# A change to a kernel

A Trainium2 kernel in raw Bass. Each change is traced through the code before it is run; then its result is given, and at the end why.

## The inputs

From the reference program:

~~~python
kernel_name = 'mk_seq_postln_d1_jaxref_r4_2717a1'
~~~

The reference program's inputs, by name, type and shape:

~~~text
L0_attn_x: float32 [16, 1024, 256]
L0_attn_Wq: float32 [256, 256]
L0_attn_bq: float32 [256]
L0_attn_Wk: float32 [256, 256]
L0_attn_bk: float32 [256]
L0_attn_Wv: float32 [256, 256]
L0_attn_bv: float32 [256]
L0_attn_Wo: float32 [256, 256]
L0_attn_bo: float32 [256]
L0_ffn_W1: float32 [1024, 256]
L0_ffn_b1: float32 [1024]
L0_ffn_W2: float32 [256, 1024]
L0_ffn_b2: float32 [256]
~~~

## The kernel

This version passes the check below. Parts that the changes do not touch are left out, as marked.

~~~python
import numpy as np
import concourse.bass as bass
from concourse import mybir
from contextlib import ExitStack
B, S, D = 16, 1024, 256
H, HD = 16, 16
F = 1024
P = 128
G = 4
HG = H // G
TQ = S // G
TL = TQ // P
TT = S // P
KC = D // P
FT = F // P
QH = 2
NQ = S // QH
STEPS = QH * TT
VW = HD + 1
PARTS = 2
TERMS = 3
ROWS = TERMS * HD
# ... lines 23 to 28 stand in the diff
EPS = 1e-5
Q_SCALE = HD ** -0.5
# ... lines 31 to 37 stand in the diff
RECIP_AT = (13, 1)
FIRST_NORM = {(2, 1): "stats 0", (2, 3): "stats 1", (3, 1): "moments 0"}
SECOND_NORM = {(0, 0): "sum 0", (0, 1): "sum 1", (0, 2): "stats 0", (0, 3): "stats 1", (1, 1): "moments 0"}
# ... lines 41 to 49 left out
    for at, table in zip(projected(b, g), PROJ_JOBS):
        if step in table:
            return "proj", at, table[step]
    if tail and step in TAIL_JOBS:
# ... lines 54 to 60 left out
    before = 4 * (STEPS - MAX_AHEAD)
# ... lines 62 to 66 left out
    at = (n + 4 * MAX_AHEAD) % (4 * STEPS)
    return b + (g + ahead) // G, (g + ahead) % G, [(at, at)]
def in_first_unit():
    before = 4 * (STEPS - MAX_AHEAD)
    parts, at = [], 0
    for n in range(before):
        p = n // 4 * 2 + n % 2
        tiles = []
# ... lines 75 to 77 left out
        parts.append(tiles)
    return parts
FIRST_TILES = in_first_unit()
def tile_of(n):
# ... lines 82 to 88 stand in the diff
        for step in END_STEPS.split(", "):
            kind, name = step.strip().split(" ", 1)
            at = quarter if kind == "new" else quarter - 1
            if 0 <= at < G:
                yield kind, at, name
def wait_used(engine, semaphore, count):
    if count > 0:
        engine.wait_ge(semaphore, count)
def build(nc, x, xt, wqk, bqk, wv, bvc, wo, bo, w1, b1, w2, b2, rope, ident, out):
# ... lines 98 to 102 left out
    AX = mybir.AxisListType
# ... lines 104 to 108 left out
    with ExitStack() as ctx:
        def sb(name, shape, dt=fp32):
            return ctx.enter_context(nc.sbuf_tensor(name, shape, dt))
        def pb(name, shape):
            return ctx.enter_context(nc.psum_tensor(name, shape, fp32))
        def sem(name):
            return ctx.enter_context(nc.semaphore(name))
        id_sb = sb("id_sb", [P, P])
        ones = sb("ones", [P, P])
        wqk_r = [sb(f"wqk_r{i}", [P, KC, 2, 2, P], fp32r) for i in range(2)]
        bqk_sb = sb("bqk_sb", [P, 2, 2])
        wv_r = [sb(f"wv_r{i}", [P, KC, D], fp32r) for i in range(2)]
        wo_sb = sb("wo_sb", [P, KC, D])
        w1_sb = sb("w1_sb", [P, KC, F], fp32r)
        w2_sb = sb("w2_sb", [P, FT, D], fp32r)
        b1_sb = sb("b1_sb", [P, FT])
        bvc_sb = sb("bvc_sb", [P, KC])
        bo_sb = sb("bo_sb", [P, D])
# ... lines 127 to 129 left out
        asum = sb("asum", [P, 2])
        thr = sb("thr", [P, 2, 2])
        xt_sb = sb("xt_sb", [P, KC, TQ])
        xt_r = [sb(f"xt_r{i}", [P, KC, TQ], fp32r) for i in range(2)]
        ev_sb = sb("ev_sb", [P, 2, TQ])
        od_sb = sb("od_sb", [P, 2, TQ])
# ... lines 136 to 139 left out
        v_st = sb("v_st", [P, G, TL, HG, VW])
        qa = [sb(f"qa{i}", [P, HALF, S], fp32r) for i in range(RING)]
        ka = [sb(f"ka{i}", [P, HALF, S], fp32r) for i in range(RING)]
        v_sb = [sb(f"v_sb{i}", [P, TT, HG, VW]) for i in range(2)]
# ... lines 144 to 150 stand in the diff
        den = sb("den", [P, H * TQ // P])
        rden = sb("rden", [P, H * TQ // P])
        att_t = sb("att_t", [P, KC, TQ])
        xn = sb("xn", [P, TL, D])
# ... lines 155 to 160 left out
        h1 = sb("h1", [P, TL, D])
        h1b = sb("h1b", [P, TL, D])
        h1_t = [sb(f"h1_t{i}", [P, KC * TQ], fp32r) for i in range(2)]
        hid = [sb(f"hid{i}", [P, 2, TQ]) for i in range(2)]
        hid_r = [sb(f"hid_r{i}", [P, FT, TQ], fp32r) for i in range(2)]
        y2 = sb("y2", [P, TL, D])
        st2 = sb("st2", [P, TL, 6])
        mv2 = sb("mv2", [P, TL, 2])
        ve2 = sb("ve2", [P, TL])
# ... lines 170 to 181 stand in the diff
            o_loaded den_loaded recip_done rd_stored rd_loaded att_done t3_ready t3_taken y_done stats_done moments_done
            var_done rstd_done h1_centred h1_done t4_ready t4_taken f_ready f_taken hid_high hid_low t4_high t6_ready t6_taken
            xn_loaded xb_done h1b_done y2_done stats2_done moments2_done var2_done rstd2_done centred res_done out_stored""".split()
        s = {n: sem(n) for n in names}
        qk_loaded = [sem(f"qk_loaded{i}") for i in range(RING)]
        v_loaded = [sem(f"v_loaded{i}") for i in range(2)]
        at_stored = [sem(f"at_stored{i}") for i in range(QH)]
        def upto(b, g, each, n):
            return b * (G * each) + (g * each + n)
        block = ctx.enter_context(nc.Block())
        QK_DMAS = 2 * 2 * TERMS
        def slot_of(b, g):
            return (b * G + g) % RING
        def loads_of(b, g):
            return ((b * G + g) // RING + 1) * 16 * QK_DMAS
# ... lines 197 to 209 stand in the diff
            cos, sin = table_of(g)
            wait_used(wait, s["roped"], upto(b, g, 2, 0))
            wait_used(wait, s["parts_done"], upto(b, g, 1, 0))
            wait.wait_ge(s["even_taken"], upto(b, g, 1, 1))
            engine.tensor_tensor(rot[:, :, 0, :], ev_sb[:, :, :], cos, ALU.mult).then_inc(s["products"], 1)
            engine.tensor_tensor(rot[:, :, 1, :], ev_sb[:, :, :], sin, ALU.mult).then_inc(s["products"], 1)
        def rotate_odd(wait, engine, b, g):
            tt = engine.tensor_tensor
            cos, sin = table_of(g)
            wait.wait_ge(s["odd_taken"], upto(b, g, 1, 1))
            tt(os_[:, :, :], od_sb[:, :, :], sin, ALU.mult).then_inc(s["products"], 1)
            tt(oc[:, :, :], od_sb[:, :, :], cos, ALU.mult).then_inc(s["products"], 1)
            wait.wait_ge(s["products"], upto(b, g, 4, 4))
# ... lines 223 to 225 left out
            tt(rot[:, :, 0, :], rot[:, :, 0, :], os_[:, :, :], ALU.subtract).then_inc(s["roped"], 1)
            tt(rot[:, :, 1, :], rot[:, :, 1, :], oc[:, :, :], ALU.add).then_inc(s["roped"], 1)
        def split(wait, engine, b, g):
            tt = engine.tensor_tensor
            wait.wait_ge(s["roped"], upto(b, g, 2, 2))
            tt(parts[:, :, :, 1, :], rot[:, :, :, :], parts[:, :, :, 0, :], ALU.subtract).then_inc(s["parts_done"], 1)
        @block.sync
        def _(sp):
            def proj_in(b, g):
                wait_used(sp, s["xt_low"], upto(b, g, 1, 0))
                sp.dma_start(xt_sb[:, :, :], xt[b].rearrange("(c p) t -> p c t", p=P)[:, :, g * TQ:(g + 1) * TQ]
                             ).then_inc(s["xt_loaded"], 16)
            def proj_out(b, g):
                sp.wait_ge(s["v_taken"], upto(b, g, 1, 1))
# ... lines 240 to 242 left out
                for i in range(2):
                    sp.dma_start(
                        qk_d[b, i].rearrange("(p e) a t -> p (e a) t", e=2)[:, :, g * TQ:(g + 1) * TQ],
                        parts[:, i].rearrange("p e a t -> p (e a) t").bitcast(fp32)).then_inc(s["parts_stored"], 16)
            def load_qk(b, g):
# ... lines 248 to 254 stand in the diff
                        for n, a in enumerate(order):
                            base = half * UPPER + n * HD
                            sp.dma_start(ring[slot_of(b, g)][base:base + HD, :, :].bitcast(fp32), rows[half, a]
                                         ).then_inc(qk_loaded[slot_of(b, g)], 16)
            def load_v(b, g):
# ... lines 260 to 266 stand in the diff
                    base = half * UPPER + ROWS
                    sp.dma_start(qa[slot_of(b, g)][base:base + MROWS, :, :].rearrange("p h t -> p (h t)").bitcast(fp32),
                                 m_d[b, g][:, half * HALF * S:(half + 1) * HALF * S]).then_inc(s["m_loaded"], 16)
            def store_attention(b, g, qh):
                sp.wait_ge(s["o_taken"], upto(b, g, QH, qh + 1))
                sp.dma_start(at_d[b, g, :, qh * NQ:(qh + 1) * NQ], at_st[qh][:, :]).then_inc(at_stored[qh], 16)
# ... lines 273 to 276 left out
            def attention_in(b, g):
                heads = at_d[b].rearrange("g (j c) s -> (g j) c s", c=P // HG)[:, :, g * TQ:(g + 1) * TQ]
                sp.wait_ge(at_stored[g // QH], upto(b, G, 16, 0))
                sp.dma_start(den[:, :], heads[:, HD, :].rearrange("h (t c) -> h t c", c=H * TQ // P)).then_inc(s["den_loaded"], 16)
                wait_used(sp, s["att_done"], upto(b, g, 1, 0))
                for c in range(KC):
                    sp.dma_start(ao[:, c, :], heads[c * H // KC:(c + 1) * H // KC, 0:HD, :]).then_inc(s["o_loaded"], 16)
                sp.wait_ge(s["recip_done"], upto(b, g, 1, 1))
                sp.dma_start(rd_d[b, g].rearrange("h (t c) -> (h t) c", c=H * TQ // P), rden[:, :]).then_inc(s["rd_stored"], 16)
# ... lines 286 to 293 left out
            def unit(b, g, tail, last, first, tail_before):
                proj = projected(b, g)
# ... lines 296 to 339 left out
            sp.wait_ge(s["rows_set"], 2 * RING)
# ... lines 341 to 356 left out
                if g > 0:
                    tail_out(B - 1, g - 1)
            tail_out(B - 1, G - 1)
# ... lines 360 to 430 stand in the diff
                    if at == 0:
                        pe.wait_ge(qk_loaded[slot_of(b, g)], loads_of(b, g))
                    pe.wait_ge(s["s1_taken"], upto(b, g, NS1, at - 1))
# ... lines 434 to 465 stand in the diff
                    last = nc.tensor.matmul(ob[32 * j:32 * j + VW, :], v_sb[g % 2][:, tt, j, :], prob[st_ % 2][:, j, :],
                                            start=(tt == 0), stop=(tt == TT - 1))
                last.then_inc(s["pv_done"], 1)
            def weigh_before(b, g, st_, first):
                if st_ > 0:
# ... lines 471 to 519 stand in the diff
            batch(1)
            for b in range(2, B - 2):
                batch(b)
# ... lines 523 to 542 stand in the diff
                wait_used(act, at_stored[qh], upto(b, g, 16, 0))
                nc.scalar.activation(at_st[qh][:, :], ob[:, :], ACT.Copy).then_inc(s["o_taken"], 1)
            def split_x(b, g):
                act.wait_ge(s["xt_loaded"], upto(b, g, 16, 16))
                wait_used(act, s["v_ready"], upto(b, g, 1, 0))
                nc.scalar.activation(xt_r[0][:, :, :], xt_sb[:, :, :], ACT.Copy).then_inc(s["xt_high"], 1)
            def proj_job(b, g, name):
                if name == "v":
                    act.wait_ge(s["v_ready"], upto(b, g, 1, 1))
                    wait_used(act, s["v_stored"], upto(b, g, 16, 0))
# ... lines 553 to 559 stand in the diff
                full = ("even", "odd")[eo]
# ... lines 561 to 581 stand in the diff
                for g in range(G):
                    for st_ in range(STEPS):
                        exps(b, g, st_, 0)
                        if st_ == TT + 1:
# ... lines 586 to 596 stand in the diff
                        if st_ == SPLIT_STEP:
                            for at in projected_next(b, g):
                                split_x(*at)
            act.wait_ge(s["weights_loaded"], 48)
            for w, raw in ((wqk_r, wqk_raw), (wv_r, wv_raw)):
                high = w[0][:, :, :, :, :].rearrange("p c i e m -> p (c i e m)") if w is wqk_r else (
                    w[0][:, :, :].rearrange("p c f -> p (c f)"))
                nc.scalar.activation(high, raw, ACT.Copy).then_inc(s["weights_high"], 1)
            nc.scalar.activation(bqk_sb[:, 0, :], bqk_sb[:, 0, :], ACT.Copy, scale=Q_SCALE).then_inc(s["bias_scaled"], 1)
            split_x(0, 0)
            act.wait_ge(s["ones_set"], 1)
            act.wait_ge(s["bias_scaled"], 1)
            for g in range(G):
# ... lines 610 to 612 left out
                if g < 2:
                    act.wait_ge(s[("w1_loaded", "w2_loaded")[g]], 16)
                    nc.scalar.activation(hid_r[g][:, :, :].rearrange("p f t -> p (f t)"),
                                         prob[g][:, :, :].rearrange("p h q -> p (h q)"),
                                         ACT.Abs, accum_out=asum[:, g:g + 1]).then_inc(s["abs_summed"], 1)
# ... lines 618 to 629 left out
        def _(dve):
            def maximum(b, g, tiles):
                for at, n in tiles:
                    j, qt, kh = tile_of(n)
                    if at == 0:
                        wait_used(dve, s["max_done"], upto(b, g, 1, 0))
                    dve.wait_ge(s["s1_ready"], upto(b, g, NS1, at + 1))
                    nc.vector.reduce_max(mxp[:, kh, j * TT + qt:j * TT + qt + 1], ms[at % 2][:, :], AX.X
                                         ).then_inc(s["s1_taken"], 1)
# ... lines 639 to 654 stand in the diff
                    dve.wait_ge(s["stats" + tag], upto(b, g, TL, tl))
                nc.vector.bn_stats(stats[:, tl, :], src[:, tl, :]).then_inc(s["stats" + tag], 1)
            def moments_of(b, g, stats, moments, var, tag):
                nc.vector.bn_aggr(moments[:, 0, :], stats[:, 0, :]).then_inc(s["moments" + tag], 1)
                dve.wait_ge(s["moments" + tag], upto(b, g, TL, 1))
                dve.wait_ge(s["stats" + tag], upto(b, g, TL, 2))
                nc.vector.tensor_scalar(var[:, 0:1], moments[:, 0, 1:2], EPS, None, ALU.add).then_inc(s["var" + tag], 1)
                nc.vector.bn_aggr(moments[:, 1, :], stats[:, 1, :]).then_inc(s["moments" + tag], 1)
# ... lines 663 to 679 stand in the diff
                    return
                kind, tl = step.split()[0], int(step.split()[-1])
                if kind == "sum":
                    wait_used(dve, s["h1_done"], upto(b, g, 1, 0))
# ... lines 684 to 688 left out
            def second_norm(b, g, step, end=False):
                if step is None:
                    return
# ... lines 692 to 698 stand in the diff
                    moments_of(b, g, st2, mv2, ve2, "2_done")
            def batch(b, tail=True, last=False, tail_before=True):
                for g in range(G):
                    nxt = not (last and g == G - 1)
                    before = b - 1 + (g - 1) // G, (g - 1) % G
                    for st_ in range(STEPS):
                        for part in range(4):
# ... lines 706 to 710 left out
                            if tail:
                                first_norm(b - 1, g, FIRST_NORM.get((st_, part)))
                            if nxt and (st_, part) == LOW_MAXIMA_AT:
                                take_low_maxima(b + (g + 1) // G, (g + 1) % G)
# ... lines 715 to 721 stand in the diff
                                elif name == "t4":
                                    take_low_parts(*at)
                                elif name == "t3":
                                    first_norm(*at, "sum 0")
                                    first_norm(*at, "sum 1")
            nc.vector.memset(ob[:, :], 0.0).then_inc(s["ob_zero"], 1)
            nc.vector.memset(v_st[:, :, :, :, :].rearrange("p g t h c -> p (g t h c)"), 1.0)
            nc.vector.memset(ones[:, :], 1.0).then_inc(s["ones_set"], 1)
            for n, (w, raw) in enumerate(((wqk_r, wqk_raw), (wv_r, wv_raw))):
# ... lines 731 to 733 left out
                nc.vector.tensor_tensor(low, raw, high, ALU.subtract).then_inc(s["weights_low"], 1)
            dve.wait_ge(s["ones_set"], 1)
            dve.wait_ge(s["rope_loaded"], 16)
            for g in range(G):
                rotate_even(dve, nc.vector, 0, g)
# ... lines 739 to 745 stand in the diff
            dve.wait_ge(s["thr_half"], 2)
            nc.vector.tensor_scalar(thr[:, 1, :], thr[:, 0, :], -1.0, None, ALU.mult).then_inc(s["thresholds_set"], 1)
            dve.wait_ge(s["thresholds_set"], 1)
            for i, w in enumerate((w1_sb, w2_sb)):
                raw = prob[i][:, :, :].rearrange("p h q -> p (h q)")
                below = hid_r[0][:, :, :].rearrange("p f t -> p (f t)")
                if i:
                    dve.wait_ge(s["ternary_done"], i)
                nc.vector.tensor_scalar(below, raw, thr[:, 1, i:i + 1], None, ALU.is_lt).then_inc(s["signs_done"], 1)
# ... lines 755 to 771 stand in the diff
            batch(1, tail_before=False)
            for b in range(2, B - 2):
# ... lines 774 to 789 left out
        def _(pool):
            def add_bias(b, g, src_done, n, src, bias, dst, used, done):
                pool.wait_ge(s[src_done], n)
                wait_used(pool, s[used], upto(b, g, TL, 0))
                for tl in range(TL):
                    last = nc.gpsimd.tensor_tensor(dst[:, tl, :], src[:, tl, :], bias[:, :], ALU.add)
# ... lines 796 to 818 left out
                nc.gpsimd.tensor_tensor(att_t[:, :, :], ao[:, :, :], ar[:, :, :], ALU.mult).then_inc(s["att_done"], 1)
# ... lines 820 to 837 left out
            def unit(b, g, tail, tail_before):
                proj = projected(b, g)
# ... lines 840 to 901 left out
    one = np.float32(1.0)
# ... lines 903 to 908 left out
def kernel(**inputs):
# ... lines 910 to 935 left out
    args = [nc.dram_tensor(n, v.shape, mybir.dt.from_np(v.dtype), kind="ExternalInput").ap() for n, v in arrays.items()]
    args.append(nc.dram_tensor("out", (B, S, D), mybir.dt.float32, kind="ExternalOutput").ap())
# ... lines 938 to 940 left out
~~~

## The check

Each version is built for the chip and then run in the instruction-level simulator with its race detector on. The run must end, and the outputs must be finite and agree with the reference within bounds. A version can fail by a data race, a semaphore race, a deadlock, NaN or inf, wrong values, a read of memory that it has not written, or a refusal by the build. The simulator fills memory that was never written with NaN and refuses most reads of bytes that still belong to an earlier tile. The race detector takes semaphore waits and drains, with what follows from them, as order. Queue order serves between TensorE's matmuls and transposes, except in the row-tile case below; on another engine it does not order a compute instruction's write after an earlier compute instruction's read, whatever the distance. It also counts as data races, when nothing orders them, two engines on one PSUM bank and 32-partition quadrant, reads included; two matmuls from different row tiles of one tiling mode into one bank and quadrant; and two Pool instructions in which different Q7 cores both read or both write the same 16 partitions, the cores being counted from each operand's start partition. A wait on an engine's compute instruction covers its earlier compute instructions. Most reads of SBUF or PSUM bytes last written under another tensor's name are refused, padding included.

## Change 1, to the kernel above

~~~diff
--- before.py
+++ after.py
@@ -23,6 +23,7 @@
 MROWS = 2
 UPPER = P // 2
 RING = 3
+SC_BANKS = 3
 HALF = HG // 2
 Q_PARTS = [0, 0, 1]
 K_PARTS = [0, 1, 0]
@@ -31,7 +32,7 @@
 NS1 = HG * TT * 2
 MAX_AHEAD = 8
 PROJ_JOBS = [{2: "e", 3: "o", 4: "v"}, {10: "e", 11: "o", 12: "v"}]
-TAIL_JOBS = {1: "t3", 6: "t4", 7: "f0", 9: "f1", 10: "f2", 11: "f3", 13: "g0", 15: "g1"}
+TAIL_JOBS = {1: "t3", 6: "t4", 7: "f0", 9: "f1", 10: "f2", 11: "f3", 12: "g0", 13: "g1", 14: "g2", 15: "g3"}
 MX_STEP = 8
 SPLIT_STEP = 13
 SECOND_SPLIT_STEP = 6
@@ -82,7 +83,7 @@
     k, upper = n // 4, n % 4 < 2
     return HALF * upper + k // TT, k % TT, n % 2
 END_STEPS = """new recip 0, new t3, old f0, new sum 0, old f1, new sum 1, new stats 0, old f2, new stats 1, new moments 0, old f3,
-               old g0, old g1, new t4, after sum 0, after sum 1, after stats 0, after stats 1,
+               old g0, old g1, old g2, old g3, new t4, after sum 0, after sum 1, after stats 0, after stats 1,
                after moments 0""".replace("\n", " ")
 def end_steps():
     for quarter in range(G + 1):
@@ -144,7 +145,7 @@
         prob = [sb(f"prob{i}", [P, HG, NQ]) for i in range(2)]
         at_st = [sb(f"at_st{i}", [P, NQ]) for i in range(QH)]
         mxp = sb("mxp", [P, 2, HG * TT])
-        mx = sb("mx", [P, HG * TT])
+        mx = sb("mx", [P, P])
         nm = sb("nm", [HG * TT, MROWS, P], fp32r)
         ao = sb("ao", [P, KC, TQ])
         ar = sb("ar", [P, KC, TQ])
@@ -170,12 +171,12 @@
         rstd2 = sb("rstd2", [P, TL])
         wqk_raw = rot[:, :, :, :].rearrange("p i a t -> p (i a t)")
         wv_raw = os_[:, :, :].rearrange("p i t -> p (i t)")
-        sc = [pb(f"sc{i}", [P, 2, NQ]) for i in range(2)]
+        sc = [pb(f"sc{i}", [P, NQ]) for i in range(SC_BANKS)]
         ms = [pb(f"ms{i}", [P, 512]) for i in range(2)]
         ob = pb("ob", [P, NQ])
-        job = pb("job", [P, 512])
+        job = [pb(f"job{i}", [P, 512]) for i in range(2)]
         names = """weights_loaded weights_high weights_low xt_high xt_low rope_loaded bias_scaled bias_spread bias_ready bias_folded consts_loaded w1_loaded w2_loaded abs_summed sums_ready thresholds_set thr_half signs_done ternary_done
-            ones_set rows_set powers_set xt_loaded even_ready even_taken odd_ready odd_taken v_ready v_taken roped products
+            ones_set mx_set halves_done rows_set powers_set xt_loaded even_ready even_taken odd_ready odd_taken v_ready v_taken roped products
             rotated parts_done parts_stored v_stored
             m_stored m_loaded s1_ready s1_taken max_done mx_ready high_done mx_taken
             s2_ready exp_done pv_done o_taken ob_zero
@@ -197,13 +198,14 @@
         def operand(ring, b, g, j, rows):
             base = j // HALF * UPPER
             return ring[slot_of(b, g)][base:base + rows, j % HALF, :]
-        def bank_of(name, end):
+        def banks_of(name, end):
             if end and name[0] == "f":
-                pair = int(name[1]) % 2
-                return f"sc{pair}", sc[pair][:, 0, :]
+                return ((sc[0], sc[1]), (sc[2], ms[1]))[int(name[1]) % 2]
             if end and name[0] == "g":
-                return "ms0", ms[0][:, :]
-            return "job", job[:, :]
+                return ms[0], ob
+            return job
+        def half_of(tokens, half):
+            return tokens[:, :].rearrange("p (k h i) -> p k h i", h=2, i=UPPER)[:, :, half, :]
         def table_of(g):
             return (cs_sb[:, i, g * TQ:(g + 1) * TQ].unsqueeze(1).broadcast_to([P, 2, TQ]) for i in range(2))
         def rotate_even(wait, engine, b, g):
@@ -248,7 +250,7 @@
                 if g == 0:
                     sp.wait_ge(s["v_stored"], upto(b, G, 16, 0))
                     sp.wait_ge(s["parts_stored"], upto(b, G, 32, 0))
-                wait_used(sp, s["s2_ready"], upto(b, g, 2 * STEPS, (1 - RING) * 2 * STEPS))
+                wait_used(sp, s["s2_ready"], upto(b, g, HG * STEPS, (1 - RING) * HG * STEPS))
                 for i, ring, order in ((1, ka, K_PARTS), (0, qa, Q_PARTS)):
                     rows = qk_d[b, i, g * HG * HD:(g + 1) * HG * HD].rearrange("(u h r) a t -> u a r h t", u=2, r=HD)
                     for half in range(2):
@@ -260,7 +262,7 @@
                 sp.dma_start(v_sb[g % 2][:, :, :, :].rearrange("p t h c -> p (t h c)"), v_d[b, g]
                              ).then_inc(v_loaded[g % 2], 16)
             def move_maxima(b, g):
-                sp.wait_ge(s["mx_taken"], upto(b, g, 1, 1))
+                sp.wait_ge(s["mx_taken"], upto(b, g, 2, 2))
                 sp.dma_start(m_d[b, g].rearrange("m (r c) -> r m c", c=P), nm[:, :, :].bitcast(fp32)).then_inc(s["m_stored"], 16)
                 sp.wait_ge(s["m_stored"], upto(b, g, 16, 16))
                 for half in range(2):
@@ -360,71 +362,86 @@
             sp.wait_ge(s["out_stored"], 16 * B * G)
         @block.tensor
         def _(pe):
-            def proj_job(b, g, kind, bank_free):
-                if kind == "e":
-                    pe.wait_ge(s["xt_low"], upto(b, g, 1, 1))
-                for what, n in bank_free:
-                    wait_used(pe, s[what], n)
-                terms = [(c, wp, xp) for c in range(KC) for wp, xp in ((0, 0), (1, 0), (0, 1))]
-                for i in range(2):
-                    for n, (c, wp, xp) in enumerate(terms):
-                        ends = {"start": n == 0, "stop": n == len(terms) - 1}
+            def in_halves(banks, terms, phase, first=True, last=True):
+                for n, pair in enumerate(terms):
+                    for half in range(2):
+                        out_ = half ^ phase
+                        stationary, moving = pair[out_]
+                        rows = slice(half * UPPER, (half + 1) * UPPER)
+                        done = nc.tensor.matmul(banks[out_], stationary[rows], moving[rows],
+                                                start=(first and phase == 0 and n == 0),
+                                                stop=(last and phase == 1 and n == len(terms) - 1))
+                return done
+            def proj_job(b, g, kind, phase, bank_free):
+                if phase == 0:
+                    if kind == "e":
+                        pe.wait_ge(s["xt_low"], upto(b, g, 1, 1))
+                    for what, n in bank_free:
+                        wait_used(pe, s[what], n)
+                terms = []
+                for c in range(KC):
+                    for wp, xp in ((0, 0), (1, 0), (0, 1)):
                         if kind == "v":
-                            last = nc.tensor.matmul(job[:, i * D:(i + 1) * D], xt_r[xp][:, c, i * P:(i + 1) * P],
-                                                    wv_r[wp][:, c, :], **ends)
+                            terms.append([(xt_r[xp][:, c, i * P:(i + 1) * P], wv_r[wp][:, c, :]) for i in range(2)])
                         else:
-                            last = nc.tensor.matmul(job[:, i * TQ:(i + 1) * TQ], wqk_r[wp][:, c, i, "eo".index(kind), :],
-                                                    xt_r[xp][:, c, :], **ends)
+                            terms.append([(wqk_r[wp][:, c, i, "eo".index(kind), :], xt_r[xp][:, c, :]) for i in range(2)])
+                last = in_halves([bank[:, 0:TQ] for bank in job], terms, phase)
                 full = {"e": "even", "o": "odd", "v": "v"}[kind]
+                if phase == 0:
+                    return last, bank_free
                 last.then_inc(s[full + "_ready"], 1)
-                return [(full + "_taken", upto(b, g, 1, 1))]
-            def tail_job(b, g, name, bank_free, end=False):
-                bank = bank_of(name, end)[1]
+                return last, [(full + "_taken", upto(b, g, 1, 1))]
+            def tail_job(b, g, name, phase, bank_free, end=False):
+                banks = [bank[:, 0:TQ] for bank in banks_of(name, end)]
+                if phase == 0:
+                    if name == "t3":
+                        pe.wait_ge(s["att_done"], upto(b, g, 1, 1))
+                    elif name == "t4":
+                        pe.wait_ge(s["h1_done"], upto(b, g, 1, 1))
+                    elif name == "f0":
+                        pe.wait_ge(s["t4_taken"], upto(b, g, 2, 2))
+                    elif name[0] == "g":
+                        pe.wait_ge(s["hid_low"], upto(b, g, FT // 2, int(name[1]) + 1))
+                    for what, n in bank_free:
+                        wait_used(pe, s[what], n)
+                if name == "t4":
+                    if phase == 1:
+                        return None, bank_free
+                    for n in range(KC * TL):
+                        for half in range(2):
+                            rows = slice(half * UPPER, (half + 1) * UPPER)
+                            last = nc.tensor.transpose(banks[half][:, n * UPPER:(n + 1) * UPPER],
+                                                       h1[rows, n % TL, n // TL * P:(n // TL + 1) * P], id_sb[rows, rows])
+                    last.then_inc(s["t4_ready"], 1)
+                    return last, [("t4_taken", upto(b, g, 2, 2))]
+                n = int(name[1])
                 if name == "t3":
-                    pe.wait_ge(s["att_done"], upto(b, g, 1, 1))
-                elif name == "t4":
-                    pe.wait_ge(s["h1_done"], upto(b, g, 1, 1))
-                elif name == "f0":
-                    pe.wait_ge(s["t4_taken"], upto(b, g, 1, 1))
-                for what, n in bank_free:
-                    wait_used(pe, s[what], n)
-                if name == "t4":
-                    for c in range(KC):
-                        for tl in range(TL):
-                            last = nc.tensor.transpose(bank[:, c * TQ + tl * P:c * TQ + (tl + 1) * P],
-                                                       h1[:, tl, c * P:(c + 1) * P], id_sb[:, :])
-                    last.then_inc(s["t4_ready"], 1)
-                    return [("t4_taken", upto(b, g, 1, 1))]
-                if name == "t3":
-                    for tl in range(TL):
-                        for c in range(KC):
-                            last = nc.tensor.matmul(bank[:, tl * D:(tl + 1) * D], att_t[:, c, tl * P:(tl + 1) * P],
-                                                    wo_sb[:, c, :], start=(c == 0), stop=(c == KC - 1))
-                    last.then_inc(s["t3_ready"], 1)
-                    return [("t3_taken", upto(b, g, TL, TL))]
-                n = int(name[1])
-                if name[0] == "f":
-                    for i in range(2):
-                        f = 2 * n + i
-                        for c in range(KC):
-                            for part in range(2):
-                                last = nc.tensor.matmul(
-                                    bank[:, i * TQ:(i + 1) * TQ], w1_sb[:, c, f * P:(f + 1) * P],
-                                    h1_t[part][:, c * TQ:(c + 1) * TQ],
-                                    start=(c == 0 and part == 0), stop=(c == KC - 1 and part == 1))
-                    last.then_inc(s["f_ready"], 1)
-                    return [("f_taken", upto(b, g, FT // 2, n + 1))]
-                for f in range(FT):
-                    if n == 0 and f % 2 == 0:
-                        pe.wait_ge(s["hid_low"], upto(b, g, FT // 2, f // 2 + 1))
-                    for part in range(2):
-                        last = nc.tensor.matmul(bank[:, n * D:(n + 1) * D], hid_r[part][:, f, n * P:(n + 1) * P],
-                                                w2_sb[:, f, :], start=(f == 0 and part == 0),
-                                                stop=(f == FT - 1 and part == 1))
-                if n == 1:
-                    last.then_inc(s["t6_ready"], 1)
-                    return [("t6_taken", upto(b, g, TL, TL))]
-                return []
+                    terms = [[(att_t[:, c, tl * P:(tl + 1) * P], wo_sb[:, c, :]) for tl in range(TL)] for c in range(KC)]
+                    last = in_halves(banks, terms, phase)
+                    ready, free = "t3_ready", [("t3_taken", upto(b, g, TL, TL))]
+                elif name[0] == "f":
+                    terms = [[(w1_sb[:, c, f * P:(f + 1) * P], h1_t[part][:, c * TQ:(c + 1) * TQ]) for f in (2 * n, 2 * n + 1)]
+                             for c in range(KC) for part in range(2)]
+                    last = in_halves(banks, terms, phase)
+                    ready, free = "f_ready", [("f_taken", upto(b, g, FT // 2, n + 1))]
+                else:
+                    terms = [[(hid_r[part][:, f, tl * P:(tl + 1) * P], w2_sb[:, f, :]) for tl in range(TL)]
+                             for f in (2 * n, 2 * n + 1) for part in range(2)]
+                    last = in_halves(banks, terms, phase, n == 0, n == FT // 2 - 1)
+                    ready, free = "t6_ready", [("t6_taken", upto(b, g, TL, TL))]
+                if phase == 0 or name in ("g0", "g1", "g2"):
+                    return last, [] if name[0] == "g" else bank_free
+                last.then_inc(s[ready], 1)
+                return last, free
+            halves = [0]
+            def whole(job_, *args):
+                for phase in range(2):
+                    last, free = job_(*args[:3], phase, *args[3:])
+                    if phase == 0 and args[2] != "t4":
+                        halves[0] += 1
+                        last.then_inc(s["halves_done"], 1)
+                        pe.wait_ge(s["halves_done"], halves[0])
+                return free
             def maximum(b, g, tiles):
                 for at, n in tiles:
                     j, qt, kh = tile_of(n)
@@ -434,32 +451,34 @@
                     nc.tensor.matmul(ms[at % 2][:, :], operand(qa, b, g, j, ROWS)[:, qt * P:(qt + 1) * P],
                                      operand(ka, b, g, j, ROWS)[:, kh * 512:(kh + 1) * 512], start=True, stop=True
                                      ).then_inc(s["s1_ready"], 1)
-            def transpose_maxima(b, g, name, bank_free):
+            def transpose_maxima(b, g, name, phase, bank_free):
+                if phase == 1:
+                    return None, bank_free
                 for what, n in bank_free:
                     wait_used(pe, s[what], n)
                 pe.wait_ge(s["max_done"], upto(b, g, 1, 1))
-                nc.tensor.transpose(job[0:HG * TT, 0:P], mx[:, :], id_sb[:, :]).then_inc(s["mx_ready"], 1)
-                return [("mx_taken", upto(b, g, 1, 1))]
-            def scores(b, g, st_, pair, first, tiles):
+                for half in range(2):
+                    rows = slice(half * UPPER, (half + 1) * UPPER)
+                    last = nc.tensor.transpose(job[half][:, 0:UPPER], mx[rows, :], id_sb[rows, rows])
+                last.then_inc(s["mx_ready"], 1)
+                return last, [("mx_taken", upto(b, g, 2, 2))]
+            def scores(b, g, st_, j, tiles):
                 qh, tt = st_ // TT, st_ % TT
-                if st_ == 0 and pair == 0:
+                n = 4 * st_ + j
+                if n == 0:
                     pe.wait_ge(s["m_loaded"], upto(b, g, 32, 32))
-                if not (first and g == 0 and st_ == 0):
-                    pe.wait_ge(s["exp_done"], upto(b, g, 2 * STEPS, 2 * st_ + pair - 1))
-                for i in range(2):
-                    j = 2 * pair + i
-                    last = nc.tensor.matmul(sc[pair][:, i, :], operand(ka, b, g, j, ROWS + MROWS)[:, tt * P:(tt + 1) * P],
-                                            operand(qa, b, g, j, ROWS + MROWS)[:, qh * NQ:(qh + 1) * NQ], start=True, stop=True)
-                    if i == 1:
-                        last.then_inc(s["s2_ready"], 1)
-                    maximum(*tiles[i])
+                wait_used(pe, s["exp_done"], upto(b, g, HG * STEPS, n + 1 - SC_BANKS))
+                nc.tensor.matmul(sc[upto(b, g, HG * STEPS, n) % SC_BANKS][:, :], operand(ka, b, g, j, ROWS + MROWS)[:, tt * P:(tt + 1) * P],
+                                 operand(qa, b, g, j, ROWS + MROWS)[:, qh * NQ:(qh + 1) * NQ], start=True, stop=True
+                                 ).then_inc(s["s2_ready"], 1)
+                maximum(*tiles)
             def weigh(b, g, st_):
                 qh, tt = st_ // TT, st_ % TT
                 if st_ == 0:
                     pe.wait_ge(v_loaded[g % 2], b * 32 + (g // 2 + 1) * 16)
                     if b == 0 and g == 0:
                         pe.wait_ge(s["ob_zero"], 1)
-                pe.wait_ge(s["exp_done"], upto(b, g, 2 * STEPS, 2 * st_ + 2))
+                pe.wait_ge(s["exp_done"], upto(b, g, HG * STEPS, HG * (st_ + 1)))
                 if tt == 0:
                     wait_used(pe, s["o_taken"], upto(b, g, QH, qh))
                 for j in range(HG):
@@ -471,49 +490,53 @@
                     weigh(b, g, st_ - 1)
                 elif not (first and g == 0):
                     weigh(b + (g - 1) // G, (g - 1) % G, STEPS - 1)
-            def run(job_, free):
+            def run(job_, phase, free):
                 stage, at, name = job_
-                return {"mx": transpose_maxima, "proj": proj_job, "tail": tail_job}[stage](*at, name, free)
+                return {"mx": transpose_maxima, "proj": proj_job, "tail": tail_job}[stage](*at, name, phase, free)[1]
             def batch(b, tail=True, last=False, first=False):
-                free = [("mx_taken", upto(b, 0, 1, 1))] + ([("t6_taken", upto(b, 0, TL, -G * TL))] if tail else [])
+                free = [("mx_taken", upto(b, 0, 2, 2))] + ([("t6_taken", upto(b, 0, TL, -G * TL))] if tail else [])
                 for g in range(G):
                     nxt = not (last and g == G - 1)
                     for st_ in range(STEPS):
                         job_ = job_at(b, g, st_, tail, nxt)
                         tiles = [maximum_tiles(b, g, 4 * st_ + n, last) for n in range(4)]
-                        scores(b, g, st_, 0, first, tiles[0:2])
+                        scores(b, g, st_, 0, tiles[0])
                         if job_:
-                            free = run(job_, free)
-                            scores(b, g, st_, 1, first, tiles[2:4])
-                            weigh_before(b, g, st_, first)
+                            free = run(job_, 0, free)
+                        scores(b, g, st_, 1, tiles[1])
+                        if job_:
+                            free = run(job_, 1, free)
                         else:
                             weigh_before(b, g, st_, first)
-                            scores(b, g, st_, 1, first, tiles[2:4])
+                        scores(b, g, st_, 2, tiles[2])
+                        scores(b, g, st_, 3, tiles[3])
+                        if job_:
+                            weigh_before(b, g, st_, first)
             pe.wait_ge(s["ones_set"], 1)
             pe.wait_ge(s["weights_low"], 2)
             free = []
             for g in range(G):
                 for name in ("e", "o", "v"):
-                    free = proj_job(0, g, name, free)
+                    free = whole(proj_job, 0, g, name, free)
             pe.wait_ge(s["v_taken"], G)
             pe.wait_ge(s["abs_summed"], 2)
-            nc.tensor.matmul(job[:, 0:2], ones[:, :], asum[:, :], start=True, stop=True).then_inc(s["sums_ready"], 1)
+            nc.tensor.matmul(job[0][:, 0:2], ones[:, :], asum[:, :], start=True, stop=True).then_inc(s["sums_ready"], 1)
             pe.wait_ge(qk_loaded[0], loads_of(0, 0))
-            for n in range(NS1 // 2):
-                if n >= 2:
-                    pe.wait_ge(s["s1_taken"], 2 * (n - 1))
-                for kh in range(2):
-                    nc.tensor.matmul(sc[n % 2][:, kh, :], operand(qa, 0, 0, n // TT, ROWS)[:, n % TT * P:(n % TT + 1) * P],
-                                     operand(ka, 0, 0, n // TT, ROWS)[:, kh * 512:(kh + 1) * 512], start=True, stop=True
-                                     ).then_inc(s["s1_ready"], 1)
+            for n in range(NS1):
+                wait_used(pe, s["s1_taken"], n + 1 - SC_BANKS)
+                j, qt, kh = tile_of(n)
+                nc.tensor.matmul(sc[n % SC_BANKS][:, :], operand(qa, 0, 0, j, ROWS)[:, qt * P:(qt + 1) * P],
+                                 operand(ka, 0, 0, j, ROWS)[:, kh * 512:(kh + 1) * 512], start=True, stop=True
+                                 ).then_inc(s["s1_ready"], 1)
             pe.wait_ge(s["s1_taken"], NS1)
             pe.wait_ge(s["consts_loaded"], 96)
             pe.wait_ge(s["bias_spread"], KC)
             pe.wait_ge(s["thr_half"], 1)
             for c in range(KC):
-                last = nc.tensor.matmul(job[:, 0:D], y2[:, c, 0:P], wo_sb[:, c, :], start=(c == 0), stop=(c == KC - 1))
+                last = nc.tensor.matmul(job[0][:, 0:D], y2[:, c, 0:P], wo_sb[:, c, :], start=(c == 0), stop=(c == KC - 1))
             last.then_inc(s["bias_ready"], 1)
-            transpose_maxima(0, 0, "mx", [("bias_folded", 1)])
+            pe.wait_ge(s["mx_set"], 1)
+            transpose_maxima(0, 0, "mx", 0, [("bias_folded", 1)])
             pe.wait_ge(s["ternary_done"], 2)
             pe.wait_ge(s["rows_set"], 2 * RING)
             batch(0, tail=False, first=True)
@@ -523,20 +546,22 @@
             batch(B - 2)
             batch(B - 1, last=True)
             weigh(B - 1, G - 1, STEPS - 1)
-            pe.wait_ge(s["exp_done"], B * G * 2 * STEPS)
+            pe.wait_ge(s["exp_done"], B * G * HG * STEPS)
             pe.wait_ge(s["s1_taken"], B * G * NS1)
-            frees = {"job": [("t6_taken", upto(B - 1, 0, TL, 0))]}
+            pe.wait_ge(s["o_taken"], B * G * QH)
+            frees = {job[0].name: [("t6_taken", upto(B - 1, 0, TL, 0))]}
             for kind, g, name in end_steps():
                 if name[0] in "tfg" and name[1].isdigit():
-                    bank = bank_of(name, True)[0]
-                    frees[bank] = tail_job(B - 1, g, name, frees.get(bank, []), True)
+                    bank = banks_of(name, True)[0].name
+                    frees[bank] = whole(tail_job, B - 1, g, name, frees.get(bank, []), True)
         @block.scalar
         def _(act):
-            def exps(b, g, st_, pair):
-                act.wait_ge(s["s2_ready"], upto(b, g, 2 * STEPS, 2 * st_ + pair + 1))
-                if pair == 0 and not (b == 0 and g == 0 and st_ < 2):
+            def exps(b, g, st_, j):
+                n = 4 * st_ + j
+                act.wait_ge(s["s2_ready"], upto(b, g, HG * STEPS, n + 1))
+                if j == 0 and not (b == 0 and g == 0 and st_ < 2):
                     act.wait_ge(s["pv_done"], upto(b, g, STEPS, st_ - 1))
-                nc.scalar.activation(prob[st_ % 2][:, 2 * pair:2 * pair + 2, :], sc[pair][:, :, :], ACT.Exp
+                nc.scalar.activation(prob[st_ % 2][:, j, :], sc[upto(b, g, HG * STEPS, n) % SC_BANKS][:, :], ACT.Exp
                                      ).then_inc(s["exp_done"], 1)
             def take_outputs(b, g, qh):
                 act.wait_ge(s["pv_done"], upto(b, g, STEPS, (qh + 1) * TT))
@@ -553,7 +578,7 @@
                     for tl in range(TL):
                         done = nc.scalar.activation(
                             v_st[:, :, tl, :, 0:HD],
-                            job[:, tl * D:(tl + 1) * D].rearrange("p (g h c) -> p g h c", g=G, h=HG), ACT.Copy)
+                            job[tl][:, 0:D].rearrange("p (g h c) -> p g h c", g=G, h=HG), ACT.Copy)
                     done.then_inc(s["v_taken"], 1)
                     return
                 eo = "eo".index(name)
@@ -561,21 +586,23 @@
                 act.wait_ge(s[full + "_ready"], upto(b, g, 1, 1))
                 wait_used(act, s["products"], upto(b, g, 4, 0))
                 for i in range(2):
-                    done = nc.scalar.activation((ev_sb, od_sb)[eo][:, i, :], job[:, i * TQ:(i + 1) * TQ], ACT.Identity,
+                    done = nc.scalar.activation((ev_sb, od_sb)[eo][:, i, :], job[i][:, 0:TQ], ACT.Identity,
                                                 bias=bqk_sb[:, i, eo:eo + 1], scale=(Q_SCALE, 1.0)[i])
                 done.then_inc(s[full + "_taken"], 1)
             def tail_job(b, g, name, end=False):
-                bank = bank_of(name, end)[1]
+                banks = banks_of(name, end)
                 if name == "t4":
                     act.wait_ge(s["t4_ready"], upto(b, g, 1, 1))
-                    nc.scalar.activation(h1_t[0][:, :], bank[:, :], ACT.Copy).then_inc(s["t4_high"], 1)
+                    for half in range(2):
+                        nc.scalar.activation(half_of(h1_t[0], half), banks[half][:, 0:TQ].rearrange("p (k i) -> p k i", i=UPPER),
+                                             ACT.Copy).then_inc(s["t4_high"], 1)
                 if name[0] == "f":
                     n = int(name[1])
                     act.wait_ge(s["f_ready"], upto(b, g, FT // 2, n + 1))
                     wait_used(act, s["hid_low"], upto(b, g, FT // 2, n - 1))
                     for i in range(2):
                         f = 2 * n + i
-                        done = nc.scalar.activation(hid[n % 2][:, i, :], bank[:, i * TQ:(i + 1) * TQ], ACT.Relu,
+                        done = nc.scalar.activation(hid[n % 2][:, i, :], banks[i][:, 0:TQ], ACT.Relu,
                                                     bias=b1_sb[:, f:f + 1])
                     done.then_inc(s["f_taken"], 1)
             def batch(b, tail=True, first=False):
@@ -586,11 +613,13 @@
                             take_outputs(b, g, 0)
                         if st_ == 1 and not (first and g == 0):
                             take_outputs(b + (g - 1) // G, (g - 1) % G, 1)
+                        exps(b, g, st_, 1)
                         job_ = job_at(b, g, st_, tail, False)
                         if job_:
                             stage, at, name = job_
                             {"proj": proj_job, "tail": tail_job}[stage](*at, name)
-                        exps(b, g, st_, 1)
+                        exps(b, g, st_, 2)
+                        exps(b, g, st_, 3)
                         if st_ == SECOND_SPLIT_STEP:
                             for at in projected(b, g)[1:]:
                                 split_x(*at)
@@ -639,16 +668,19 @@
             def combine(b, g):
                 dve.wait_ge(s["s1_taken"], upto(b, g, NS1, NS1))
                 wait_used(dve, s["mx_ready"], upto(b, g, 1, 0))
-                nc.vector.tensor_tensor(mx[:, :], mxp[:, 0, :], mxp[:, 1, :], ALU.max).then_inc(s["max_done"], 1)
+                nc.vector.tensor_tensor(mx[:, 0:HG * TT], mxp[:, 0, :], mxp[:, 1, :], ALU.max).then_inc(s["max_done"], 1)
             def take_maxima(b, g):
                 dve.wait_ge(s["mx_ready"], upto(b, g, 1, 1))
                 wait_used(dve, s["m_stored"], upto(b, g, 16, 0))
-                nc.vector.tensor_scalar(nm[:, 0, :], job[0:HG * TT, 0:P], -1.0, None, ALU.mult
-                                        ).then_inc(s["high_done"], 1)
+                for half in range(2):
+                    nc.vector.tensor_scalar(nm[:, 0, half * UPPER:(half + 1) * UPPER], job[half][0:HG * TT, 0:UPPER], -1.0, None,
+                                            ALU.mult).then_inc(s["high_done"], 1)
             def take_low_maxima(b, g):
-                dve.wait_ge(s["high_done"], upto(b, g, 1, 1))
-                nc.vector.scalar_tensor_tensor(out=nm[:, 1, :], in0=job[0:HG * TT, 0:P], scalar=-1.0, in1=nm[:, 0, :],
-                                               op0=ALU.mult, op1=ALU.subtract).then_inc(s["mx_taken"], 1)
+                for half in range(2):
+                    dve.wait_ge(s["high_done"], upto(b, g, 2, half + 1))
+                    queries = slice(half * UPPER, (half + 1) * UPPER)
+                    nc.vector.scalar_tensor_tensor(out=nm[:, 1, queries], in0=job[half][0:HG * TT, 0:UPPER], scalar=-1.0,
+                                                   in1=nm[:, 0, queries], op0=ALU.mult, op1=ALU.subtract).then_inc(s["mx_taken"], 1)
             def statistics(b, g, tl, src_done, src, stats, tag):
                 dve.wait_ge(s[src_done], upto(b, g, TL, tl + 1))
                 if tl:
@@ -663,17 +695,18 @@
                 dve.wait_ge(s["moments" + tag], upto(b, g, TL, 2))
                 nc.vector.tensor_scalar(var[:, 1:2], moments[:, 1, 1:2], EPS, None, ALU.add).then_inc(s["var" + tag], 1)
             def take_low_parts(b, g):
-                dve.wait_ge(s["t4_high"], upto(b, g, 1, 1))
-                nc.vector.tensor_tensor(h1_t[1][:, :], job[:, :], h1_t[0][:, :], ALU.subtract
-                                        ).then_inc(s["t4_taken"], 1)
+                for half in range(2):
+                    dve.wait_ge(s["t4_high"], upto(b, g, 2, half + 1))
+                    nc.vector.tensor_tensor(half_of(h1_t[1], half), job[half][:, 0:TQ].rearrange("p (k i) -> p k i", i=UPPER),
+                                            half_of(h1_t[0], half), ALU.subtract).then_inc(s["t4_taken"], 1)
             def invert(b, g):
                 dve.wait_ge(s["den_loaded"], upto(b, g, 16, 16))
                 wait_used(dve, s["rd_stored"], upto(b, g, 16, 0))
                 nc.vector.reciprocal(rden[:, :], den[:, :]).then_inc(s["recip_done"], 1)
-            def add_residual(b, g, tl, product, other_done, other, dst, bank):
+            def add_residual(b, g, tl, product, other_done, other, dst, banks):
                 dve.wait_ge(s[product + "_ready"], upto(b, g, 1, 1))
                 dve.wait_ge(s[other_done], upto(b, g, 1, 1))
-                nc.vector.tensor_tensor(dst[:, tl, :], bank[:, tl * D:(tl + 1) * D], other[:, tl, :], ALU.add
+                nc.vector.tensor_tensor(dst[:, tl, :], banks[tl][:, 0:D], other[:, tl, :], ALU.add
                                         ).then_inc(s[product + "_taken"], 1)
             def first_norm(b, g, step):
                 if step is None:
@@ -692,7 +725,7 @@
                 kind, tl = step.split()[0], int(step.split()[-1])
                 if kind == "sum":
                     wait_used(dve, s["out_stored"], upto(b, g, 16, 0))
-                    add_residual(b, g, tl, "t6", "h1b_done", h1b, y2, bank_of("g7", end)[1])
+                    add_residual(b, g, tl, "t6", "h1b_done", h1b, y2, banks_of("g3", end))
                 elif kind == "stats":
                     statistics(b, g, tl, "t6_taken", y2, st2, "2_done")
                 else:
@@ -715,7 +748,7 @@
                             if (st_, part) == RECIP_AT and prepared(b, g)[0] >= 0:
                                 invert(*prepared(b, g))
                             job_ = job_at(b, g, st_, tail, nxt)
-                            if part == 1 and job_:
+                            if part == (2 if job_ and job_[2] == "t4" else 1) and job_:
                                 stage, at, name = job_
                                 if stage == "mx":
                                     take_maxima(*at)
@@ -739,7 +772,7 @@
                 rotate_odd(dve, nc.vector, 0, g)
                 split(dve, nc.vector, 0, g)
             dve.wait_ge(s["sums_ready"], 1)
-            nc.vector.tensor_scalar(thr[:, 1, :], job[:, 0:2], 1.0 / (D * F), EPS, ALU.mult, ALU.add
+            nc.vector.tensor_scalar(thr[:, 1, :], job[0][:, 0:2], 1.0 / (D * F), EPS, ALU.mult, ALU.add
                                     ).then_inc(s["thr_half"], 1)
             dve.wait_ge(s["thr_half"], 1)
             nc.vector.tensor_scalar(thr[:, 0, :], thr[:, 1, :], 0.5, None, ALU.mult).then_inc(s["thr_half"], 1)
@@ -755,17 +788,19 @@
                 dve.wait_ge(s["signs_done"], i + 1)
                 nc.vector.scalar_tensor_tensor(out=w[:, :, :].rearrange("p c f -> p (c f)"), in0=raw, scalar=thr[:, 0, i:i + 1], in1=below,
                                                op0=ALU.is_gt, op1=ALU.subtract).then_inc(s["ternary_done"], 1)
-            for n in range(NS1 // 2):
-                dve.wait_ge(s["s1_ready"], 2 * n + 2)
-                nc.vector.reduce_max(mxp[:, 0, n:n + 1], sc[n % 2][:, :, :], AX.XY).then_inc(s["s1_taken"], 2)
-            dve.wait_ge(s["s1_taken"], NS1)
-            nc.vector.tensor_copy(mx[:, :], mxp[:, 0, :]).then_inc(s["max_done"], 1)
+            nc.vector.memset(mx[:, :], 0.0).then_inc(s["mx_set"], 1)
+            dve.wait_ge(s["mx_set"], 1)
+            for n in range(NS1):
+                j, qt, kh = tile_of(n)
+                dve.wait_ge(s["s1_ready"], n + 1)
+                nc.vector.reduce_max(mxp[:, kh, j * TT + qt:j * TT + qt + 1], sc[n % SC_BANKS][:, :], AX.X).then_inc(s["s1_taken"], 1)
+            combine(0, 0)
             dve.wait_ge(s["consts_loaded"], 96)
             for c in range(KC):
                 nc.vector.tensor_scalar(y2[:, c, 0:P], ones[:, :], bvc_sb[:, c:c + 1], None, ALU.mult
                                         ).then_inc(s["bias_spread"], 1)
             dve.wait_ge(s["bias_ready"], 1)
-            nc.vector.tensor_tensor(bo_sb[:, :], job[:, 0:D], bo_sb[:, :], ALU.add).then_inc(s["bias_folded"], 1)
+            nc.vector.tensor_tensor(bo_sb[:, :], job[0][:, 0:D], bo_sb[:, :], ALU.add).then_inc(s["bias_folded"], 1)
             take_maxima(0, 0)
             take_low_maxima(0, 0)
             batch(0, tail=False, tail_before=False)
~~~

### Trace

1. The diff, hunk by hunk.
- Constants: SC_BANKS = 3; TAIL_JOBS gets g0..g3 at steps 12..15; END_STEPS gets "old g2, old g3".
- Buffers: `mx` goes from [P,32] to [P,P]; `sc` becomes three one-bank tensors, `job` two; new semaphores mx_set and halves_done.
- `banks_of` returns a pair of banks; `half_of` picks 64-token halves.
- SP: s2_ready counts HG*STEPS per unit, mx_taken 2.
- PE: `in_halves`, the phased `proj_job` and `tail_job`, `whole`, single-bank `scores`, maxima transposed in halves, `batch` reordered.
- ACT: four `exps` per step; results read from two banks, t4_high twice.
- DVE: high_done, mx_taken and t4_taken twice; t4 taken at part 2; the first maxima go through `combine`.

2. Space. PSUM: sc 3 + ms 2 + ob 1 + job 2 = 8 banks of 2 KiB, exactly 16 KiB. SBUF grows by 384 bytes per partition for `mx`, which is small.

3. Score rotation. `scores` number n waits exp_done ≥ n+1-3. At n=0..2 nothing is required; n=3 waits 1, and bank 0 was read by exp 0. Middle, unit-local n=33: wait 31, so exps 0..30 are done, and 30 used the same bank. At n=63 the wait is 61, covering 60. `exps` selects the bank by the same absolute number, so a crossing of units keeps the rotation (64 mod 3 = 1 is absorbed by `upto`). `weigh` waits 4*(st_+1), all four probabilities. `load_qk` waits (g-2)*64, three units back. These close.

4. Maxima. `mx` columns 32..127 are zeroed by `memset`, with mx_set waited by DVE and PE. The transpose gives [128, 64] per half; the readers take partitions 0:32. Half h goes to columns h*64 of `nm`. high_done and mx_taken go up by 2 per unit, and `move_maxima` waits `upto(b, g, 2, 2)`. Prologue: tile n uses sc[n%3] and waits s1_taken ≥ n-2, so tile n-3 has been reduced. Closed.

5. t4. n = 0..3 gives tl = n%2, c = n//2; bank `half` gets 64 tokens at n*64. `half_of` views 512 columns as (4, 2, 64), so token block k = c*2+tl agrees. Each bank receives only one row tile. ACT increments t4_high twice, DVE t4_taken twice, and f0 waits 2. Closed.

6. Layout of `in_halves`. `rows = slice(half * UPPER, (half + 1) * UPPER)` gives contraction over partitions 0..63 or 64..127, hence two row tiles of one mode. Phase 0: half 0 to bank 0, half 1 to bank 1. Phase 1: half 0 to bank 1, half 1 to bank 0. The start flags are set once per bank in phase 0, so the sums themselves come out as intended. Question: what orders a bank's move from one row tile to the other? The Trainium skill's PSUM page says different row tiles may not access one bank at the same time, and that software must synchronise them. The check does not take queue order across row tiles.

7. Prologue, `whole(proj_job, 0, g, name, free)`. After phase 0, `last.then_inc(s["halves_done"], 1)` and `pe.wait_ge(s["halves_done"], halves[0])`. The last matmul is waited, covering earlier ones. Between jobs, `even_taken`, `odd_taken` and `v_taken` follow the readies. So "e", "o" and "v" close for g=0 through 3.

8. Steady batch, first job step: b=0, g=0, st_=2, if projected there (`job_at` is partly left out; any job step has the same shape). PE issues scores 0, phase 0, scores 1, phase 1. Phase 0 ends with row tile 64 writing job[1]; phase 1 begins with row tile 0 writing job[1]. `run` discards `last` and increments nothing at phase 0. Does a wait in scores 1 cover phase 0? n = 4*st_+1, so it waits exp_done ≥ 4*st_-1; the last such exp reads a score of the previous step. `maximum` waits s1_taken ≥ at-1, so tiles up to at-2. In a steady unit at = 4*st_+33 before the wrap, and at-2 is tile 3 of the previous step. Both were issued before phase 0. The first unit's tile lists are partly left out, but a tile needed there must also be issued after phase 0 for its taking to count, and only tiles[1] sits between the phases. Consecutive entries of that list could give such a wait only if there are three or more; later units have one.

9. So in a steady unit with a tail, such as b=1, f0 at step 7, nothing orders phase 0's row-tile-64 write of job[1] before phase 1's row-tile-0 write of it. The intervening score 1 is row tile 0 (j=1, base 0) and goes to sc. The maximum tile with n%4 = 1 is row tile 64 and goes to ms. Neither supplies a completion wait. The same holds for job[0] the other way round.

10. Could g0 phase 1 and g1 phase 0 (steps 12 and 13) be ordered? tiles[2] of step 12 follows phase 1; the maximum of step 13, tiles[0], waits for it, and runs before g1 phase 0. That wait reaches back over phase 1, so this pair closes; only the pair within a step stays open.

11. End of the kernel: "old g0, old g1, old g2, old g3" through `whole`. g0 phase 1 ends with row tile 64 writing bank ms[0]. g0 returns `[]` and increments nothing. g1 phase 0 waits `hid_low` for 2, made from f1 before g0, then issues row tile 0 into ms[0]. `whole` waits only after phase 0, not after phase 1. These two matmuls are adjacent with no wait covering the former. The same open pair is found again at g1/g2 and g2/g3, with nothing left out between them.

12. Other places. A hang: PE now waits a job's bank before scores 1, when only tile 0 has been issued. t3 waits for t6_taken, given by DVE at part 0 and part 1 of step 0, before step 1. f1 at step 9 waits mx_taken; LOW_MAXIMA_AT is left out, so that place stays undecided. ACT takes a job after exp 1, and PE's phase 1 needs only score 1 issued: no cycle. The bank collision of g0 at step 12 with the second projection's "v" mirrors the existing 10 and 11 collision, where `job_at` prefers the projection; `projected` is left out.

13. Weighing. Numbers are sound in every traced path and the semaphore counts agree. The faults are PSUM bank accesses by two row tiles with nothing but queue order between: phase 0 to phase 1 inside batches, met first, and g0 to g1 at the end, plainest of all. The outputs could even come out right, but the check counts an unordered pair as a data race. Forecast: a data race on a PSUM bank.

Verdict before the run: it fails with a data race (chance of passing: 14 in 100).

### Result

The version failed with a data race.

~~~text
PsumBankConflict: PSUM bank conflict (core 0): PE WRITE(job1) and the earlier PE WRITE(job1) both use PSUM bank 7, partitions 0-31, and nothing orders them: the earlier instruction is PE instruction #400 and engine PE is only synchronized with PE instructions through #388. PSUM collision: two Tensor Engine matmuls from different row tiles (stationary operands at SBUF partitions 64 and 0, tiling mode 64x128) write the same PSUM bank quadrant (partitions 0-127 and 0-127) without ordering. The PE array runs different row tiles of one tiling mode concurrently; on trn2 this is NRT error 1004 (PSUM_COLLISION) at 4 or more fp32 columns per matmul and silently wrong sums at 1-2 columns.
Prior Instruction I-3442 :  PE Matmult out=[dt.float32@job1_set:[[512, 128], [1, 256]]] in=[dt.float32r@xt_r1_set+33024:[[512, 64], [1, 256]], dt.float32r@wqk_r0_set+66304:[[1024, 64], [1, 128]]] start_tensor_calc=False stop_tensor_calc=False tile_size=(64, 128) tile_position=(64, 0) 
Current Instruction I-3449 :  PE Matmult out=[dt.float32@job1_set:[[512, 128], [1, 256]]] in=[dt.float32r@xt_r0_set:[[512, 64], [1, 256]], dt.float32r@wqk_r0_set+256:[[1024, 64], [1, 128]]] start_tensor_calc=False stop_tensor_calc=False tile_size=(64, 128) tile_position=(0, 0) 
~~~

## Trying a fix

Steps 8, 9 and 11 found this. PE #400, row tile 0, writes job1, bank 7, in phase 1; the earlier row-tile-64 write is phase 0's last matmul, with PE synchronized only through #388. `in_halves` must supply completion waits at both kinds of boundary.

~~~diff
--- before.py
+++ after.py
@@ -364,4 +364,6 @@
         def _(pe):
             def in_halves(banks, terms, phase, first=True, last=True):
+                if phase == 1 or not first:
+                    pe.wait_ge(s["halves_done"], halves[0])
                 for n, pair in enumerate(terms):
                     for half in range(2):
@@ -372,4 +374,7 @@
                                                 start=(first and phase == 0 and n == 0),
                                                 stop=(last and phase == 1 and n == len(terms) - 1))
+                if phase == 0 or not last:
+                    halves[0] += 1
+                    done.then_inc(s["halves_done"], 1)
                 return done
             def proj_job(b, g, kind, phase, bank_free):
@@ -435,11 +440,7 @@
                 return last, free
             halves = [0]
-            def whole(job_, *args):
+            def whole(job_, b, g, name, free, *end):
                 for phase in range(2):
-                    last, free = job_(*args[:3], phase, *args[3:])
-                    if phase == 0 and args[2] != "t4":
-                        halves[0] += 1
-                        last.then_inc(s["halves_done"], 1)
-                        pe.wait_ge(s["halves_done"], halves[0])
+                    last, free = job_(b, g, name, phase, free, *end)
                 return free
             def maximum(b, g, tiles):
~~~

Each phase 0 now ends with an increment that phase 1 waits for, and g0, g1 and g2 also increment after phase 1 for the next job. Every count is waited before the next increment, and no matmul increments twice. `whole` also passes t4's release on. The added waits depend only on issued matmuls. The main risk is a hidden deadlock at f1 if the left-out `LOW_MAXIMA_AT` lies too late. Chance of passing: 77 in 100.

The patched version passed the check.

The pass confirms the cure: completion waits now stand at every phase change and across g0 to g3. The patched version was not run on a chip. "PE #400, row tile 0" is false: #400 is the earlier write, from row tile 64. The forecast's f1 risk rested on an unprinted line; no hang came. For the change to t4's release in `whole`, the need is unproven.

## Why change 1 failed

The Trainium skill's PSUM page, whose rule the message repeats, decides the case: different row tiles may not access one bank at once, and software must order them. Before the change these jobs used whole 128-row operands, so none of them passed its bank from one row tile to another.

A chip is exposed too. Score matmuls stand between the reported two, so whether they really overlap was not run; the closing g0/g1 pair is adjacent.

The trace in hindsight. The forecast was right, for the real cause. Steps 8 and 9 decided it, and both hold. Step 10 is too wide. Its wait comes from a maximum tile in step 13, and the last batch's final units likely have no such tiles, since `s1_taken` ends at `B * G * NS1`. There step 13's score 0 waits only for `exp_done` 50, which reaches score 1 of step 12, issued before g0's phase 1, so g0 to g1 stays open there too. That pair was not reached by the failing run; the patched version orders it. The result settles step 8's doubt about the first unit's left-out tile lists: no wait there reached past #388, so none covered phase 0. Step 11's second fault, g0 to g1 at the end, was not reached either; the patched version closes it with the increment after g0's phase 1. Step 12 left `LOW_MAXIMA_AT` and `projected` open, as unprinted lines; the patched version, with the same job order, ran without a hang.

To carry over. When a contraction is split into row tiles that swap PSUM banks, look, at every swap, for a wait that covers the earlier row tile's write, directly or through another engine, in each caller and across accumulating jobs, since a helper used only in the prologue and tail may hold the only one.
